# A change to a kernel

A Trainium2 kernel in raw Bass. Each change is traced through the code before it is run; then its result is given, and at the end why.

## The inputs

From the reference program:

~~~python
kernel_name = 'mk_xattn_ffn_d2_seqx_r8_c143a3'
~~~

The reference program's inputs, by name, type and shape:

~~~text
x: float32 [2, 256, 128]
ctx_1024: float32 [2, 512, 128]
mask_BxS2_bf1: bool [2, 512]
L0_xattn_Wq: float32 [128, 128]
L0_xattn_Wk: float32 [128, 128]
L0_xattn_Wv: float32 [128, 128]
L0_xattn_Wo: float32 [128, 128]
L0_xattn_bo: float32 [128]
L0_ffn_W_router: float32 [128, 8]
L0_ffn_b_router: float32 [8]
L0_ffn_W1: float32 [8, 128, 512]
L0_ffn_b1: float32 [8, 512]
L0_ffn_W2: float32 [8, 512, 128]
L0_ffn_b2: float32 [8, 128]
L1_xattn_cos: float32 [512, 32]
L1_xattn_sin: float32 [512, 32]
L1_xattn_ln_lat_g: float32 [128]
L1_xattn_ln_lat_b: float32 [128]
L1_xattn_ln_ctx_g: float32 [128]
L1_xattn_ln_ctx_b: float32 [128]
L1_xattn_Wq: float32 [128, 1024]
L1_xattn_Wkv: float32 [128, 2048]
L1_xattn_Wo: float32 [1024, 128]
L1_xattn_bo: float32 [128]
L1_ffn_weight: float32 [128, 128]
L1_ffn_bias: float32 [128]
~~~

## The kernel

This version passes the check below. Parts that the changes do not touch are left out, as marked.

~~~python
import math
from contextlib import ExitStack
import numpy as np
import concourse.bass as bass
from concourse import mybir
P = 128
B, S, S2, D = 2, 256, 512, 128
T, C = B * S, B * S2
TT, CT = T // P, C // P
QT, KT = S // P, S2 // P
H = 16
DK0 = D // H
DK1 = 64
HALF = DK1 // 2
PAIRS = H // 2
G = H // 4
E, FF, FT = 8, 4 * D, 4
NPART = 3
STACK = NPART * DK0
MASK_ROW = NPART * STACK
MAX_ROW = MASK_ROW + NPART
ALL_ROWS = MAX_ROW + NPART
NEG = 1.0e10
EPS = 1e-5
# ... lines 25 to 33 stand in the diff
    ctx = ExitStack()
    with ctx:
        def sb(name, shape, dt=f32):
            return ctx.enter_context(nc.sbuf_tensor(name, shape, dt))
        def over(name, shape, dt, offset):
            return nc.alloc_sbuf_tensor_at(name, shape, dt, offset=offset)
        def next_at():
            return (nc.sbuf_base + 31) // 32 * 32
        def sem(name):
            return ctx.enter_context(nc.semaphore(name))
# ... lines 44 to 48 left out
        Ks = reg_k[:, :].bitcast(bf16).rearrange("p (b h t) -> p b h t", b=B, h=H)
        kst0 = over("kst0", [P, H, S2], f32r, reg_k_at)
        reg_q = sb("reg_q", [P, 4096])
        Qs = reg_q[:, :].bitcast(bf16).rearrange("p (b h t) -> p b h t", b=B, h=H)
        rk1 = reg_q[:, :].rearrange("p (g h t) -> p g h t", g=G, h=2)
        wo1 = reg_q[:, 0:PAIRS * D].rearrange("p (a d) -> p a d", a=PAIRS)
# ... lines 55 to 58 left out
        qz = reg_p[:, 0:512].rearrange("p (t d) -> p t d", t=TT)
# ... lines 60 to 62 left out
        kf = reg_z[:, 0:1024]
        qf = reg_z[:, 1024:1536]
        res = reg_z[:, 1536:2048]
        res2 = res[:, 0:S]
        kparts = reg_z[:, 2048:2048 + 768].bitcast(bf16).rearrange("p (j t) -> p j t", j=NPART)
        qparts = reg_z[:, 2816:2816 + 384].bitcast(bf16).rearrange("p (j t) -> p j t", j=NPART)
        kparts1 = reg_z[:, 3200:3200 + 768].bitcast(bf16).rearrange("p (j t) -> p j t", j=NPART)
        reg_y = sb("reg_y", [P, 384])
        qparts1 = reg_y[:, :].bitcast(bf16).rearrange("p (j t) -> p j t", j=NPART)
        o0 = reg_z[:, 0:2048].rearrange("p (g q) -> p g q", g=B * G)
        hT = reg_z[:, 2048:4096].rearrange("p (r f t) -> p r f t", r=2, f=FT)
        oT1 = reg_z[:, :].rearrange("p (b a t) -> p b a t", b=B, a=PAIRS)
        w1_at = next_at()
        w1 = sb("w1", [P, E, FF])
# ... lines 77 to 82 stand in the diff
        ctx_tok = sb("ctx_tok", [P, CT, D])
        wq1 = ctx_tok[:, :, :].rearrange("p c d -> p (c d)")
        ctxT = sb("ctxT", [P, C])
        x = sb("x", [P, TT, D])
        xb = sb("xb", [P, TT, D])
        xb_flat = xb[:, :, :].rearrange("p t d -> p (t d)")
        y = sb("y", [P, TT, D])
        yT = sb("yT", [P, T])
        l0w = sb("l0w", [P, 4, D])
        wk1_at = next_at()
        wk1 = sb("wk1", [P, 2 * G, P])
# ... lines 94 to 96 left out
        reg_r = sb("reg_r", [P, 2 * S2])
        cosT, sinT = reg_r[:, 0:S2], reg_r[:, S2:2 * S2]
        qq = [over(f"qq{i}", [P, 2, 2 * S], f32r, at) for i, at in enumerate((wk1_at, reg_r_at))]
        maskb = sb("maskb", [P, C], u8)
# ... lines 101 to 113 stand in the diff
        tri = sb("tri", [P, E, E])
        mhalf = sb("mhalf", [P, 1])
        onesb = sb("onesb", [NPART, S2], bf16)
        done_col = sb("done_col", [P, 1])
        st = sb("st", [P, CT + TT, 6])
        mv = sb("mv", [P, CT + TT, 2])
        ve = sb("ve", [P, CT + TT])
        rstd = sb("rstd", [P, CT + TT])
        shift = sb("shift", [P, CT])
        nmax = sb("nmax", [P, 2 * B, QT * H // 2])
# ... lines 124 to 136 left out
        wgt = sb("wgt", [P, TT, E])
        qw = sb("qw", [P, 2, D], bf16)
        sc = sb("sc", [P, 8])
        st2 = [ctx.enter_context(nc.psum_tensor(f"st{i}", [P, 1024], f32)) for i in range(2)]
# ... lines 141 to 149 stand in the diff
        stats = sem("stats")
        pow_done = sem("pow_done")
        dve_step = sem("dve_step")
        normed = sem("normed")
# ... lines 154 to 160 stand in the diff
        stack = [sem(f"stack{b}") for b in range(B)]
        ctx_shift, ctx_normed = sem("ctx_shift"), sem("ctx_normed")
        ctxn = sem("ctxn")
        v1_ps, v1_sb = sem("v1_ps"), sem("v1_sb")
        mx_ps, mx_done = sem("mx_ps"), sem("mx_done")
        misc_ps, misc_done = sem("misc_ps"), sem("misc_done")
        mt_parts = sem("mt_parts")
        max_rows = [sem(f"max_rows{q}") for q in range(2 * B)]
        st_ps, st_exp = sem("st_ps"), sem("st_exp")
        clipped, summed = sem("clipped"), sem("summed")
        pv0, o0_sb = sem("pv0"), sem("o0_sb")
        yT_sb = sem("yT_sb")
        rt_lg, rt_ex, rt_w = sem("rt_lg"), sem("rt_ex"), sem("rt_w")
        h_ps, h_sb, y_ps, y_acc = sem("h_ps"), sem("h_sb"), sem("y_ps"), sem("y_acc")
        rot_m, rkey_sb = sem("rot_m"), sem("rkey_sb")
        kh_sb, kl_sb = sem("kh_sb"), sem("kl_sb")
        kst_out = [[sem(f"kst{b}_out{i}") for i in range(2)] for b in range(B)]
        xbias, x_new = sem("xbias"), sem("x_new")
        q1_ps, qh_sb, ql_sb = sem("q1_ps"), sem("qh_sb"), sem("ql_sb")
        pv1, o1_sb = sem("pv1"), sem("o1_sb")
        sc_ps, sc_sb = sem("sc_ps"), sem("sc_sb")
        qz_sb, qz_ps, qzT_sb, f_ps, fin = (sem(n) for n in ("qz_sb", "qz_ps", "qzT_sb", "f_ps", "fin"))
# ... lines 183 to 200 stand in the diff
        for u in range(UNITS):
            order.append(("st", u))
            next_maxima(1)
# ... lines 204 to 249 left out
        order += [("w1p", 0, 3), ("o1", UNITS // 2 - 1), ("w1p", 3, PAIRS - 1), ("w1o", 1)]
        misc = {}
        norm = {}
        for item in order:
# ... lines 254 to 260 stand in the diff
            i -= G
            return kround[:, 2 * (i % 2):2 * (i % 2) + 2, :], rk1[:, i // 2 * 2:i // 2 * 2 + 2, i % 2, :]
        def stacked(b, h):
            return kst0[:, h, :] if b == 0 else kst1[h // (H // 2)][:, h % (H // 2), :]
# ... lines 265 to 267 left out
                return kst0[r:r + HALF, 4 * g + j:4 * g + j + 5:4, :].bitcast(f32)
            return kst1[g // 2][r:r + HALF, j:j + 5:4, :].bitcast(f32)
        @block.sync
# ... lines 271 to 296 stand in the diff
                    sp.dma_start(Ks[i * STACK:(i + 1) * STACK, b, :, :].rearrange("p h t -> p (h t)"),
                                 k_scr[b].rearrange("d j h t -> (d j) (h t)")).then_inc(stack[b], 16)
                sp.wait_ge(scr_q[b], 16)
                for i in range(NPART):
                    sp.dma_start(Qs[i * STACK:(i + 1) * STACK, b, :, :].rearrange("p h t -> p (h t)"),
                                 q_scr[b, i].rearrange("(d h) t -> d (h t)", h=H)[:, None, :]
                                 .broadcast_to([DK0, NPART, H * S])).then_inc(stack[b], 16)
            for q in range(2 * B):
                b, h0 = q // 2, 8 * (q % 2)
                sp.wait_ge(mt_parts, q + 1)
# ... lines 307 to 313 stand in the diff
                sp.wait_ge(kl_sb, 2 * i + 2)
                for half in range(2):
                    for part in range(2):
# ... lines 317 to 320 left out
            sp.wait_ge(h_ps, B * E * FT)
            sp.wait_ge(y_ps, B * E)
            for i in range(G):
                sp.wait_ge(kl_sb, G + i + 1)
                for part in range(2):
                    for j in range(4):
                        sp.dma_start(stacked_half(1, i // 2 * 2, j, part, i % 2),
# ... lines 328 to 336 stand in the diff
            steps = [0]
            def link(ins):
                steps[0] += 1
                ins.then_inc(pool_step, 1)
                pool.wait_ge(pool_step, steps[0])
# ... lines 342 to 347 stand in the diff
                                         base=0, pattern=[[-1, P]], channel_multiplier=1))
            link(nc.gpsimd.tensor_copy(identb[:, :], ident[:, :]))
            nc.gpsimd.affine_select(out=tri[:, :, :], in_=tri[:, :, :], compare_op=ALU.is_ge, fill=0.0,
                                    base=-1, pattern=[[1, E], [-1, E]], channel_multiplier=0).then_inc(consts, 1)
            pool.wait_ge(consts, 1)
            powers = [0]
            def power(tiles, first=CT):
                powers[0] += 1
# ... lines 356 to 362 stand in the diff
            link(nc.gpsimd.tensor_tensor(mval[:, 1, :], mval[:, 0, :], mpart[:, 0, :], ALU.subtract))
# ... lines 364 to 387 stand in the diff
                kind = item[0]
                if kind == "mt":
                    pool.wait_ge(misc_done, misc[item])
                    dst = maxpart[:, item[1], :, :]
                    link(nc.gpsimd.tensor_copy(dst[:, 1, :], maxres[:, :]))
                    nc.gpsimd.tensor_tensor(dst[:, 2, :], maxres[:, :], dst[:, 1, :], ALU.subtract).then_inc(mt_parts, 1)
# ... lines 394 to 396 left out
                elif kind == "ln1":
                    _, b, i = item
# ... lines 399 to 412 left out
                elif kind == "s1":
# ... lines 414 to 421 left out
                    nc.gpsimd.tensor_tensor(sums[:, u % 4, :], half_sums[:, 0, :], half_sums[:, 1, :],
                                            ALU.add).then_inc(summed, 1)
                elif kind == "w1o":
# ... lines 425 to 427 left out
                    nc.gpsimd.tensor_tensor(xb[:, b * QT:(b + 1) * QT, :], x[:, b * QT:(b + 1) * QT, :],
                                            bias2[:, None, :].broadcast_to([P, QT, D]), ALU.add).then_inc(xbias, 1)
        @block.scalar
        def _(act):
            def load(dst, src, s):
# ... lines 433 to 463 stand in the diff
                last = nc.scalar.activation(ctx_tok[:, c, :], ctx_tok[:, c, :], ACT.Identity, scale=rstd[:, c:c + 1],
                                            bias=shift[:, c:c + 1])
# ... lines 466 to 476 stand in the diff
                    values(item[1])
                elif kind == "st":
                    u = item[1]
                    act.wait_ge(st_ps, u + 1)
# ... lines 481 to 494 stand in the diff
                    act.wait_ge(pv0, g + 1)
                    if g == 0:
                        act.wait_ge(stack[1], 16 * 2 * NPART)
                    nc.scalar.activation(o0[:, g, :], bank[6][:, 0:S], ACT.Copy).then_inc(o0_sb, 1)
# ... lines 499 to 529 left out
                elif kind == "s1":
# ... lines 531 to 537 left out
                    nc.scalar.activation(prob[:, u % RING1, :], st2[u % 2][:, :], ACT.Exp,
                                         scale=DK1 ** -0.5).then_inc(st_exp, 1)
        @block.vector
        def _(dve):
            steps = [0]
            def link(ins):
                steps[0] += 1
                ins.then_inc(dve_step, 1)
                dve.wait_ge(dve_step, steps[0])
            norms = [0]
            def norm_stats(src, first, tiles, at=CT):
                for t in range(tiles):
                    last = nc.vector.bn_stats(st[:, at + t, :], src[:, first + t, :])
                link(last)
                for t in range(tiles):
                    last = nc.vector.bn_aggr(mv[:, at + t, :], st[:, at + t, :])
# ... lines 554 to 599 stand in the diff
                if kind == "mx":
# ... lines 601 to 608 stand in the diff
                    src = bank[7][0:H, 0:P]
                    dst = maxpart[:, q, :, :]
# ... lines 611 to 613 left out
                    nc.vector.tensor_tensor(maxres[:, :], src, dst[:, 0, :], ALU.subtract).then_inc(misc_done, 1)
# ... lines 615 to 700 left out
                        dve.wait_ge(y_acc, n + 1)
                        nc.vector.tensor_copy(done_col[:, :], x[:, b * QT, 0:1]).then_inc(x_new, 1)
# ... lines 703 to 709 stand in the diff
                    take(item)
                    nc.vector.tensor_tensor(r[:, 0, 1, :], bank[7], sinT, ALU.mult)
                    nc.vector.tensor_tensor(r[:, 1, 0, :], bank[7], cosT, ALU.mult).then_inc(misc_done, 1)
                    nc.vector.tensor_tensor(r[:, 0, 0, :], bank[6], cosT, ALU.mult)
                    nc.vector.tensor_tensor(r[:, 1, 1, :], bank[6], sinT, ALU.mult).then_inc(rot_m, 1)
                elif kind == "ks":
                    i = item[1]
                    dve.wait_ge(kh_sb, i + 1)
                    rounded, rest = key_parts(i)
# ... lines 719 to 763 left out
            nc.vector.scalar_tensor_tensor(out=qz[:, :, :], in0=bank[6].rearrange("p (t d) -> p t d", t=TT),
                                           scalar=sc[:, 7:8], in1=xb[:, :, :], op0=ALU.mult, op1=ALU.add).then_inc(fin, 1)
        @block.tensor
        def _(pe):
            def mm(o, l, r, start=True, stop=True):
                return nc.tensor.matmul(o, l, r, start=start, stop=stop)
            def transposes(src, first, tiles, dst):
                for t in range(tiles):
# ... lines 772 to 807 stand in the diff
                if item in misc:
                    free(item)
                if kind == "v1":
                    values(item[1])
# ... lines 812 to 830 stand in the diff
                    u = item[1]
                    b, h = u // H, u % H
# ... lines 833 to 839 stand in the diff
                        last = mm(st2[u % 2][:, k * S:(k + 1) * S], Ks[0:ALL_ROWS, b, h, k * P:(k + 1) * P], Qs[0:ALL_ROWS, b, h, :])
                    last.then_inc(st_ps, 1)
                elif kind == "pv":
                    _, g, k = item
                    b = g // G
                    if k == 0:
                        pe.wait_ge(st_exp, 4 * g + 4)
                        pe.wait_ge(o0_sb, g + 1)
# ... lines 848 to 872 left out
                elif kind in ("yt", "l1t"):
                    b = item[1]
                    pe.wait_ge(normed, norm[("wo", b) if kind == "yt" else ("ln1", b, 2)])
# ... lines 876 to 882 stand in the diff
                elif kind == "wt":
                    b = item[1]
                    pe.wait_ge(rt_w, b + 1)
                    for t in range(QT):
                        last = nc.tensor.transpose(bank[7][0:E, t * P:(t + 1) * P], wgt[:, b * QT + t, :], ident[:, :])
# ... lines 888 to 893 stand in the diff
                elif kind == "hid":
                    n = item[1]
                    b, e = n // E, n % E
                    if n == 0:
                        pe.wait_ge(st_exp, UNITS)
                        pe.wait_ge(in_w1, 16)
                    if n % E == 0:
                        pe.wait_ge(misc_done, misc[("yt", b)])
# ... lines 902 to 1018 left out
def kernel(**inputs):
    import concourse.bacc as bacc
    from concourse.bass_utils import run_bass_kernel_spmd
    v = {n: np.asarray(a) for n, a in inputs.items()}
# ... lines 1023 to 1050 stand in the diff
~~~

## The check

Each version is built for the chip and then run in the instruction-level simulator with its race detector on. The run must end, and the outputs must be finite and agree with the reference within bounds. A version can fail by a data race, a semaphore race, a deadlock, NaN or inf, wrong values, a read of memory that it has not written, or a refusal by the build. The simulator fills memory that was never written with NaN and refuses most reads of bytes that still belong to an earlier tile.

## Change 1, to the kernel above

~~~diff
--- before.py
+++ after.py
@@ -25,9 +25,11 @@
 CLIP = 11.0
 RING = 8
 RING1 = 6
-EARLY = 4
 UNITS = B * H
 MAGIC = 1.5 * 2.0 ** 23
+SMALL = 4 * D + E * FT + 2 * E
+ZROWS = DK0 + 1
+MXRING = 6
 def build(nc, a, out):
     f32, f32r, bf16, u8 = mybir.dt.float32, mybir.dt.float32r, mybir.dt.bfloat16, mybir.dt.uint8
     ALU, ACT, AX = mybir.AluOpType, mybir.ActivationFunctionType, mybir.AxisListType
@@ -77,6 +79,10 @@
         w2_at = next_at()
         w2 = sb("w2", [P, E, FT, D])
         wv1 = reg_p[:, 7168:8192]
+        kz = over("kz", [P, G, S2], f32, w1_at)
+        qz0 = over("qz0", [P, G, S], f32, w1_at + 4 * G * S2)
+        wz = over("wz", [P, 2, G, P], f32, w1_at + 4 * G * (S2 + S))
+        zmask = over("zmask", [P, S2], f32, w2_at)
         kst1 = [over(f"kst1_{i}", [P, H // 2, S2], f32r, at) for i, at in enumerate((w1_at, w2_at))]
         v1 = sb("v1", [P, CT, H * DK1])
         v0 = sb("v0", [P, CT, H, DK0 + 1])
@@ -101,13 +107,13 @@
         mask16 = sb("mask16", [16, C // 16], u8)
         mval = sb("mval", [16, 2, C // 16])
         mpart = sb("mpart", [16, NPART, C // 16], bf16)
-        bias0, bias1, bias2 = (sb(n, [P, D]) for n in ("bias0", "bias1", "bias2"))
+        small = sb("small", [P, SMALL])
+        bias0, bias1, bias2, wf = (small[:, i * D:(i + 1) * D] for i in range(4))
+        b1 = small[:, 4 * D:4 * D + E * FT].rearrange("p (e f) -> p e f", e=E)
+        wr, brow = small[:, 4 * D + E * FT:4 * D + E * FT + E], small[:, 4 * D + E * FT + E:SMALL]
         lncol = sb("lncol", [P, 4])
-        wr = sb("wr", [P, E])
-        brow = sb("brow", [P, E])
-        b1 = sb("b1", [P, E, FT])
         b2 = sb("b2", [E, D])
-        wf = sb("wf", [P, D])
+        row = sb("row", [P, 6])
         ident = sb("ident", [P, P])
         identb = sb("identb", [P, P], bf16)
         ones = sb("ones", [P, P])
@@ -141,9 +147,12 @@
         b4, b5, b6, b7 = (ctx.enter_context(nc.psum_tensor(f"b{i}", [P, 512], f32)) for i in (4, 5, 6, 7))
         bank = [st2[0][:, 0:512], st2[0][:, 512:1024], st2[1][:, 0:512], st2[1][:, 512:1024],
                 b4[:, :], b5[:, :], b6[:, :], b7[:, :]]
-        in_x, in_w0, in_ctxT0, in_ctxT1, in_mask, in_maskb, in_ctx, in_cols, in_wv, in_rope, in_wk, in_small, in_w1, in_w2, \
-            in_wq, in_wo = (sem("in_" + n) for n in (
-                "x", "w0", "ctxT0", "ctxT1", "mask", "maskb", "ctx", "cols", "wv", "rope", "wk", "small", "w1", "w2", "wq", "wo"))
+        in_x0, in_x1, in_w0, in_w0v, in_ctxT0, in_ctxT1, in_mask, in_maskb, in_ctx, in_cols, in_wv, in_rope, in_wk, in_small, \
+            in_b2, in_w1, in_w2, in_wq, in_wo = (sem("in_" + n) for n in (
+                "x0", "x1", "w0", "w0v", "ctxT0", "ctxT1", "mask", "maskb", "ctx", "cols", "wv", "rope", "wk", "small",
+                "b2", "w1", "w2", "wq", "wo"))
+        row_sb, wz_zero, wz_sb = sem("row_sb"), sem("wz_zero"), sem("wz_sb")
+        kz_ps, kz_sb, qz0_ps, qz0_sb = sem("kz_ps"), sem("kz_sb"), sem("qz0_ps"), sem("qz0_sb")
         consts = sem("consts")
         ones_set, in_ones = sem("ones_set"), sem("in_ones")
         pool_step = sem("pool_step")
@@ -154,7 +163,7 @@
         tr = sem("tr")
         k0_ps, q0_ps, v0_ps = sem("k0_ps"), sem("q0_ps"), sem("v0_ps")
         q0_f, v0_sb = sem("q0_f"), sem("v0_sb")
-        kf_sb, parts, parts1 = sem("kf_sb"), sem("parts"), sem("parts1")
+        kf_sb, parts = sem("kf_sb"), sem("parts")
         mparts = sem("mparts")
         scr_k, scr_q = [sem(f"scr_k{b}") for b in range(B)], [sem(f"scr_q{b}") for b in range(B)]
         scr_m, mask_rows = sem("scr_m"), sem("mask_rows")
@@ -183,18 +192,39 @@
         stored = sem("stored")
         block = ctx.enter_context(nc.Block())
         order = []
-        maxima = [("mx", q, i) for q in range(2 * B) for i in range(H)]
+        maxima = [("mx", g // 2, 8 * (g % 2) + 2 * j + t) for g in range(G) for t in range(QT) for j in range(4)]
+        maxima += [("mx", q, i) for q in range(B, 2 * B) for i in range(H)]
         def next_maxima(n):
             for _ in range(min(n, len(maxima))):
                 order.append(maxima.pop(0))
-                if order[-1][2] == 1 and order[-1][1]:
-                    order.append(("mt", order[-1][1] - 1))
-            if order[-1][0] == "st" and ("mt", 2 * B - 1) not in order:
-                order.append(("mt", 2 * B - 1))
-        for n in range(EARLY, 2 * CT):
-            next_maxima(2)
-            order.append(("v1", n))
-        next_maxima(3 * H // 2 + 2 - 2 * (2 * CT - EARLY))
+                if order[-1] == ("mx", 2, 3):
+                    order.append(("mt", 1))
+                elif order[-1] == ("mx", 3, 3):
+                    order.append(("mt", 2))
+            if order[-1] == ("st", H):
+                order.append(("mt", 3))
+        values_left = list(range(2 * CT))
+        v1_bank, v1_after = {}, {}
+        bank_user = {6: None, 7: None}
+        def next_values(n, at):
+            for _ in range(n):
+                v = values_left.pop(0)
+                v1_bank[v], v1_after[v] = at, bank_user[at]
+                bank_user[at] = ("v1", v)
+                order.append(("v1", v))
+                at = 13 - at
+        for burst in range(2 * G):
+            order.extend(maxima.pop(0) for _ in range(4))
+            if burst == 1:
+                order.append(("ctx",))
+            if burst == 4:
+                next_values(1, 6)
+                mt_after = bank_user[7]
+                order.append(("mt", 0))
+                bank_user[7] = ("mt", 0)
+            elif burst >= 2:
+                next_values(2 if burst < 6 else 3, 7 if burst == 7 else 6)
+        next_values(len(values_left), 6)
         tail = [[("t1", b * QT), ("t1", b * QT + 1), ("t2", b), ("wo", b), ("yt", b), ("rt", b), ("wt", b), ("b2", b)]
                 for b in range(B)]
         tail_at = dict(zip((20, 21, 22, 24, 27, 29), tail[0]))
@@ -254,7 +284,9 @@
             if item[0] in ("mt", "t1", "t2", "wo", "yt", "rt", "wt", "b2", "kp", "l1t", "w1o"):
                 misc[item] = len(misc) + 1
             if item[0] in ("wo", "w1o") or item[0] == "ln1" and item[2]:
-                norm[item] = 2 + len(norm)
+                norm[item] = 3 + len(norm)
+        def mx_bank(n):
+            return n % MXRING if n < UNITS else 4 + n % 2
         def key_parts(i):
             if i < G:
                 return rot[:, i, :, 1, :], rot[:, i, :, 0, :]
@@ -271,26 +303,33 @@
         def _(sp):
             def load(dst, src, s):
                 sp.dma_start(dst, src).then_inc(s, 16)
-            load(x[:, :, :], a["x"].rearrange("t p d -> p t d"), in_x)
-            load(l0w[:, :, :], a["l0w"].rearrange("n p d -> p n d"), in_w0)
+            load(x[:, 0:QT, :], a["x"][:, 0:QT, :], in_x0)
+            load(l0w[:, 0:2, :], a["l0w"][:, 0:2, :], in_w0)
             load(ctxT[:, 0:S2], a["ctxT"][:, 0:S2], in_ctxT0)
+            load(x[:, QT:TT, :], a["x"][:, QT:TT, :], in_x1)
+            load(ctx_tok[:, :, :], a["ctx"], in_ctx)
             load(ctxT[:, S2:2 * S2], a["ctxT"][:, S2:2 * S2], in_ctxT1)
-            load(ctx_tok[:, :, :], a["ctx"].rearrange("t p d -> p t d"), in_ctx)
+            load(l0w[:, 2:4, :], a["l0w"][:, 2:4, :], in_w0v)
+            load(wv1, a["wv1"], in_wv)
+            sp.wait_ge(ones_set, 1)
+            sp.dma_start(Ks[MAX_ROW:ALL_ROWS, :, :, :].rearrange("j b h n -> j (b h) n"),
+                         onesb[:, None, :].broadcast_to([NPART, B * H, S2])).then_inc(in_ones, 16)
+            sp.dma_start(Qs[MASK_ROW:MAX_ROW, :, :, :].rearrange("j b (g h) n -> j (b g) (h n)", h=2),
+                         onesb[:, None, :].broadcast_to([NPART, B * H // 2, S2])).then_inc(in_ones, 16)
             sp.wait_ge(mparts, 1)
             sp.dma_start(m_scr.rearrange("j (p n) -> p j n", p=16), mpart[:, :, :]).then_inc(scr_m, 16)
             for b in range(B):
                 kp = kparts if b == 0 else kparts1
                 qp = qparts if b == 0 else qparts1
-                done = parts if b == 0 else parts1
                 for j in range(NPART):
-                    sp.wait_ge(done, j + 1)
+                    sp.wait_ge(parts, (NPART + 1) * b + j + 1)
                     sp.dma_start(k_scr[b, :, j], kp[:, j, :]).then_inc(scr_k[b], 16)
                 if b == 0:
                     sp.wait_ge(scr_m, 16)
                     for c in range(B):
                         sp.dma_start(Ks[MASK_ROW:MASK_ROW + NPART, c, :, :],
                                      m_scr[:, None, c * S2:(c + 1) * S2].broadcast_to([NPART, H, S2])).then_inc(mask_rows, 16)
-                sp.wait_ge(done, NPART + 1)
+                sp.wait_ge(parts, (NPART + 1) * (b + 1))
                 sp.dma_start(q_scr[b].rearrange("i p t -> p i t"), qp).then_inc(scr_q[b], 16)
                 sp.wait_ge(scr_k[b], 16 * NPART)
                 for i in range(NPART):
@@ -307,7 +346,7 @@
                 for j in range(NPART):
                     sp.dma_start(Qs[MAX_ROW + j:MAX_ROW + j + 1, b, h0:h0 + 8, :].rearrange("j h (t n) -> j (h t) n", t=QT),
                                  maxpart[:, q, j, :]).then_inc(max_rows[q], 16)
-            sp.wait_ge(tr, 3)
+            sp.wait_ge(tr, 4)
             sp.dma_start(wq1, a["wq1"]).then_inc(in_wq, 16)
             sp.wait_ge(st_ps, UNITS)
             for i in range(G // 2):
@@ -328,9 +367,9 @@
                                      key_parts(G + i)[part][HALF * j:HALF * (j + 1), :, :]).then_inc(kst_out[1][i % 2], 16)
             for i in range(2):
                 sp.wait_ge(kst_out[1][i], 16 * 8)
-            sp.dma_start(wo1, a["wo1"].rearrange("(a p) d -> p a d", p=P)).then_inc(in_wo, 16)
+            sp.dma_start(wo1, a["wo1"]).then_inc(in_wo, 16)
             sp.wait_ge(fin, 1)
-            sp.dma_start(out.rearrange("t p d -> p t d"), qz[:, :, :]).then_inc(stored, 16)
+            sp.dma_start(out, qz[:, :, :]).then_inc(stored, 16)
             sp.wait_ge(stored, 16)
         @block.gpsimd
         def _(pool):
@@ -342,6 +381,7 @@
             nc.gpsimd.memset(onesb[:, :], 1.0).then_inc(ones_set, 1)
             nc.gpsimd.memset(mhalf[:, :], -0.5)
             nc.gpsimd.memset(ones[:, :], 1.0)
+            nc.gpsimd.memset(wz[:, :, :, :], 0.0).then_inc(wz_zero, 1)
             nc.gpsimd.memset(tri[:, :, :], 1.0)
             link(nc.gpsimd.memset(ident[:, :], 0.0))
             link(nc.gpsimd.affine_select(out=ident[:, :], in_=ident[:, :], compare_op=ALU.not_equal, fill=1.0,
@@ -356,7 +396,7 @@
                 pool.wait_ge(stats, powers[0])
                 nc.gpsimd.tensor_tensor(rstd[:, first:first + tiles], ve[:, first:first + tiles],
                                         mhalf[:, :].broadcast_to([P, tiles]), ALU.pow).then_inc(pow_done, 1)
-            power(TT)
+            power(QT)
             pool.wait_ge(in_mask, 16)
             link(nc.gpsimd.tensor_scalar(mval[:, 0, :], mask16[:, :], NEG, NEG, ALU.mult, ALU.subtract))
             link(nc.gpsimd.tensor_copy(mpart[:, 0, :], mval[:, 0, :]))
@@ -364,24 +404,29 @@
             link(nc.gpsimd.tensor_copy(mpart[:, 1, :], mval[:, 1, :]))
             nc.gpsimd.tensor_tensor(mpart[:, 2, :], mval[:, 1, :], mpart[:, 1, :], ALU.subtract).then_inc(mparts, 1)
             pool.wait_ge(mparts, 1)
+            power(QT, CT + QT)
             link(nc.gpsimd.memset(v0[:, :, :, DK0:DK0 + 1], 1.0))
-            power(CT, 0)
             done_parts = [0]
             def part(ins):
                 done_parts[0] += 1
-                ins.then_inc(parts1, 1)
-                pool.wait_ge(parts1, done_parts[0])
-            pool.wait_ge(kf_sb, 2)
-            part(nc.gpsimd.tensor_copy(kparts1[:, 0, :], kf[:, S2:2 * S2]))
-            link(nc.gpsimd.tensor_tensor(xb_flat, kf[:, S2:2 * S2], kparts1[:, 0, :], ALU.subtract))
-            part(nc.gpsimd.tensor_copy(kparts1[:, 1, :], xb_flat))
-            part(nc.gpsimd.tensor_tensor(kparts1[:, 2, :], xb_flat, kparts1[:, 1, :], ALU.subtract))
-            pool.wait_ge(q0_f, 1)
-            link(nc.gpsimd.tensor_copy(qparts1[:, 0, :], qf[:, S:2 * S]))
-            link(nc.gpsimd.tensor_tensor(xb_flat[:, 0:S], qf[:, S:2 * S], qparts1[:, 0, :], ALU.subtract))
-            link(nc.gpsimd.tensor_copy(qparts1[:, 1, :], xb_flat[:, 0:S]))
-            part(nc.gpsimd.tensor_tensor(qparts1[:, 2, :], xb_flat[:, 0:S], qparts1[:, 1, :], ALU.subtract))
-            pool.wait_ge(in_small, 16 * 8)
+                ins.then_inc(parts, 1)
+                pool.wait_ge(parts, done_parts[0])
+            for b in range(B):
+                kp, qp = (kparts, qparts) if b == 0 else (kparts1, qparts1)
+                keys, queries, rest = kf[:, b * S2:(b + 1) * S2], qf[:, b * S:(b + 1) * S], xb_flat[:, 0:S]
+                pool.wait_ge(kf_sb, b + 1)
+                part(nc.gpsimd.tensor_copy(kp[:, 0, :], keys))
+                link(nc.gpsimd.tensor_tensor(xb_flat, keys, kp[:, 0, :], ALU.subtract))
+                part(nc.gpsimd.tensor_copy(kp[:, 1, :], xb_flat))
+                part(nc.gpsimd.tensor_tensor(kp[:, 2, :], xb_flat, kp[:, 1, :], ALU.subtract))
+                pool.wait_ge(q0_f, b + 1)
+                link(nc.gpsimd.tensor_copy(qp[:, 0, :], queries))
+                link(nc.gpsimd.tensor_tensor(rest, queries, qp[:, 0, :], ALU.subtract))
+                link(nc.gpsimd.tensor_copy(qp[:, 1, :], rest))
+                part(nc.gpsimd.tensor_tensor(qp[:, 2, :], rest, qp[:, 1, :], ALU.subtract))
+                if b == 0:
+                    power(CT, 0)
+            pool.wait_ge(in_small, 16)
             nc.gpsimd.tensor_tensor(xb[:, :, :], x[:, :, :], bias0[:, None, :].broadcast_to([P, TT, D]),
                                     ALU.add).then_inc(xbias, 1)
             for item in order:
@@ -433,31 +478,36 @@
                 act.dma_start(dst, src).then_inc(s, 16)
             load(maskb[:, :], a["mask"].broadcast_to([P, C]), in_maskb)
             load(mask16[:, :], a["mask"].rearrange("a (p n) -> (a p) n", p=16), in_mask)
-            load(lncol[:, :], a["lncol"], in_cols)
-            load(wv1, a["wv1"], in_wv)
-            act.wait_ge(ones_set, 1)
-            act.dma_start(Ks[MAX_ROW:ALL_ROWS, :, :, :].rearrange("j b h n -> j (b h) n"),
-                          onesb[:, None, :].broadcast_to([NPART, B * H, S2])).then_inc(in_ones, 16)
-            act.dma_start(Qs[MASK_ROW:MAX_ROW, :, :, :].rearrange("j b (g h) n -> j (b g) (h n)", h=2),
-                          onesb[:, None, :].broadcast_to([NPART, B * H // 2, S2])).then_inc(in_ones, 16)
-            for dst, name in ((bias0, "bias0"), (brow, "brow"), (bias1, "bias1"), (bias2, "bias2")):
-                load(dst[:, :], a[name].broadcast_to([P, dst.shape[1]]), in_small)
-            load(wr[:, :], a["wr"], in_small)
-            load(b1[:, :, :], a["b1"], in_small)
-            load(b2[:, :], a["b2"], in_small)
-            load(wf[:, :], a["wf"], in_small)
+            act.wait_ge(wz_zero, 1)
+            act.wait_ge(in_w0, 16)
+            for i in range(2):
+                last = nc.scalar.activation(wz[:, i, :, :].rearrange("p g (j r) -> p g j r", r=32)[:, :, :, 0:DK0],
+                                            l0w[:, i, :].rearrange("p (d g j) -> p g j d", g=G, j=4), ACT.Copy)
+            last.then_inc(wz_sb, 1)
             def values(n):
                 act.wait_ge(v1_ps, n + 1)
-                nc.scalar.activation(v1[:, n // 2, 512 * (n % 2):512 * (n % 2) + 512], bank[n % 4],
+                nc.scalar.activation(v1[:, n // 2, 512 * (n % 2):512 * (n % 2) + 512], bank[v1_bank[n]],
                                      ACT.Copy).then_inc(v1_sb, 1)
             act.wait_ge(tr, 1)
-            nc.scalar.activation(yT[:, :], bank[7], ACT.Copy).then_inc(yT_sb, 1)
+            nc.scalar.activation(yT[:, 0:S], bank[7][:, 0:S], ACT.Copy).then_inc(yT_sb, 1)
+            act.wait_ge(row_sb, 1)
+            for i in range(2):
+                act.wait_ge(qz0_ps, i + 1)
+                nc.scalar.activation(qz0[:, 2 * i:2 * i + 2, :], bank[6 + i].rearrange("p (g q) -> p g q", g=2), ACT.Identity,
+                                     scale=1.0 / math.sqrt(DK0), bias=row[:, 3:4]).then_inc(qz0_sb, 1)
             act.wait_ge(q0_ps, 1)
-            nc.scalar.activation(qf, bank[6], ACT.Copy, scale=1.0 / math.sqrt(DK0)).then_inc(q0_f, 1)
+            nc.scalar.activation(qf[:, 0:S], bank[5][:, 0:S], ACT.Copy, scale=1.0 / math.sqrt(DK0)).then_inc(q0_f, 1)
+            act.wait_ge(tr, 2)
+            nc.scalar.activation(yT[:, S:2 * S], bank[6][:, 0:S], ACT.Copy).then_inc(yT_sb, 1)
+            act.wait_ge(q0_ps, 2)
+            nc.scalar.activation(qf[:, S:2 * S], bank[7][:, 0:S], ACT.Copy, scale=1.0 / math.sqrt(DK0)).then_inc(q0_f, 1)
+            load(lncol[:, :], a["lncol"], in_cols)
+            load(small[:, :], a["small"], in_small)
+            load(b2[:, :], a["b2"], in_b2)
             for i in range(2):
                 act.wait_ge(v0_ps, i + 1)
                 nc.scalar.activation(v0[:, 4 * i:4 * i + 4, :, 0:DK0],
-                                     bank[2 + i].rearrange("p (c h d) -> p c h d", c=4, h=H),
+                                     bank[6 + i].rearrange("p (c h d) -> p c h d", c=4, h=H),
                                      ACT.Copy).then_inc(v0_sb, 1)
             act.wait_ge(ctx_shift, 1)
             for c in range(CT):
@@ -466,11 +516,9 @@
             last.then_inc(ctx_normed, 1)
             act.wait_ge(in_cols, 16)
             for i in range(2):
-                act.wait_ge(tr, 2 + i)
-                nc.scalar.activation(ctxT[:, 512 * i:512 * i + 512], bank[i], ACT.Identity,
+                act.wait_ge(tr, 3 + i)
+                nc.scalar.activation(ctxT[:, 512 * i:512 * i + 512], bank[6 + i], ACT.Identity,
                                      scale=lncol[:, 2:3], bias=lncol[:, 3:4]).then_inc(ctxn, 1)
-            for n in range(EARLY):
-                values(n)
             for item in order:
                 kind = item[0]
                 if kind == "v1":
@@ -481,14 +529,15 @@
                     if u >= RING:
                         act.wait_ge(pv0, u // 4 - 1)
                     if u == 1:
-                        load(w1[:, :, :], a["w1"].rearrange("e p f -> p e f"), in_w1)
+                        act.wait_ge(mx_done, UNITS)
+                        load(w1[:, :, :], a["w1"], in_w1)
                     elif u == 6:
-                        load(w2[:, :, :, :], a["w2"].rearrange("e (f p) d -> p e f d", p=P), in_w2)
+                        act.wait_ge(kz_sb, G)
+                        load(w2[:, :, :, :], a["w2"], in_w2)
                     elif u == 12:
                         load(wk1[:, :, :], a["wk1"].rearrange("p (n c) -> p n c", n=2 * G), in_wk)
-                    elif 16 <= u < 20:
-                        load(cosT[32 * (u - 16):32 * (u - 15), :], a["cosT"], in_rope)
-                        load(sinT[32 * (u - 16):32 * (u - 15), :], a["sinT"], in_rope)
+                    elif u == 16:
+                        load(reg_r[:, :], a["rope"], in_rope)
                     nc.scalar.activation(prob[:, u % RING, :], st2[u % 2][:, :], ACT.Exp).then_inc(st_exp, 1)
                 elif kind == "pv" and item[2] == KT - 1:
                     g = item[1]
@@ -554,46 +603,47 @@
                 link(last)
                 nc.vector.tensor_scalar_add(ve[:, at:at + tiles], mv[:, at:at + tiles, 1], EPS).then_inc(stats, 1)
                 norms[0] += 1
-            def norm_apply(dst, src, first, tiles):
-                dve.wait_ge(pow_done, norms[0])
+            def norm_apply(dst, src, first, tiles, at=CT, power=None):
+                dve.wait_ge(pow_done, power or norms[0])
                 for t in range(tiles):
-                    last = nc.vector.tensor_scalar(dst[:, first + t, :], src[:, first + t, :], mv[:, CT + t, 0:1],
-                                                   rstd[:, CT + t:CT + t + 1], ALU.subtract, ALU.mult)
+                    last = nc.vector.tensor_scalar(dst[:, first + t, :], src[:, first + t, :], mv[:, at + t, 0:1],
+                                                   rstd[:, at + t:at + t + 1], ALU.subtract, ALU.mult)
                 last.then_inc(normed, 1)
             def layer_norm(dst, src, first, tiles):
                 norm_stats(src, first, tiles)
                 norm_apply(dst, src, first, tiles)
-            done_parts = [0]
-            def part(ins):
-                done_parts[0] += 1
-                ins.then_inc(parts, 1)
-                dve.wait_ge(parts, done_parts[0])
             def take(item):
                 dve.wait_ge(misc_ps, misc[item])
-            dve.wait_ge(in_x, 16)
-            norm_stats(x, 0, TT)
-            norm_apply(y, x, 0, TT)
+            dve.wait_ge(consts, 1)
+            strip = ident[:, :].rearrange("p (j r) -> p j r", r=32)
+            nc.vector.tensor_reduce(row[:, 3:4], strip[:, :, DK0], AX.X, ALU.add)
+            nc.vector.tensor_reduce(row[:, 4:5], strip[:, :, DK0 + 1], AX.X, ALU.add)
+            link(nc.vector.tensor_reduce(row[:, 5:6], strip[:, :, 0:DK0], AX.XY, ALU.add))
+            nc.vector.scalar_tensor_tensor(out=row[:, 0:1], in0=row[:, 3:4], scalar=NEG, in1=row[:, 5:6],
+                                           op0=ALU.mult, op1=ALU.add)
+            nc.vector.scalar_tensor_tensor(out=row[:, 1:2], in0=row[:, 3:4], scalar=-NEG, in1=row[:, 4:5],
+                                           op0=ALU.mult, op1=ALU.add)
+            nc.vector.tensor_tensor(row[:, 2:3], row[:, 3:4], row[:, 4:5], ALU.add).then_inc(row_sb, 1)
+            dve.wait_ge(in_x0, 16)
+            norm_stats(x, 0, QT)
             dve.wait_ge(in_maskb, 16)
+            dve.wait_ge(row_sb, 1)
+            link(nc.vector.tensor_scalar(zmask[:, :], maskb[:, 0:S2], row[:, 0:1], row[:, 1:2], ALU.mult, ALU.add))
+            norm_apply(y, x, 0, QT)
+            dve.wait_ge(in_x1, 16)
+            norm_stats(x, QT, QT, at=CT + QT)
             dve.wait_ge(k0_ps, 1)
             nc.vector.tensor_tensor(kf[:, 0:S2], bank[4], maskb[:, 0:S2], ALU.mult).then_inc(kf_sb, 1)
-            dve.wait_ge(kf_sb, 1)
-            part(nc.vector.tensor_copy(kparts[:, 0, :], kf[:, 0:S2]))
-            link(nc.vector.tensor_tensor(res, kf[:, 0:S2], kparts[:, 0, :], ALU.subtract))
-            part(nc.vector.tensor_copy(kparts[:, 1, :], res))
-            part(nc.vector.tensor_tensor(kparts[:, 2, :], res, kparts[:, 1, :], ALU.subtract))
-            dve.wait_ge(q0_f, 1)
-            link(nc.vector.tensor_copy(qparts[:, 0, :], qf[:, 0:S]))
-            link(nc.vector.tensor_tensor(res2, qf[:, 0:S], qparts[:, 0, :], ALU.subtract))
-            link(nc.vector.tensor_copy(qparts[:, 1, :], res2))
-            part(nc.vector.tensor_tensor(qparts[:, 2, :], res2, qparts[:, 1, :], ALU.subtract))
+            for g in range(G):
+                dve.wait_ge(kz_ps, g + 1)
+                nc.vector.scalar_tensor_tensor(out=kz[:, g, :], in0=bank[g], scalar=row[:, 2:3], in1=zmask[:, :],
+                                               op0=ALU.add, op1=ALU.mult).then_inc(kz_sb, 1)
+                if g == 1:
+                    norm_apply(y, x, QT, QT, at=CT + QT)
             dve.wait_ge(in_ctx, 16)
             norm_stats(ctx_tok, 0, CT, at=0)
             dve.wait_ge(k0_ps, 2)
-            nc.vector.tensor_tensor(kf[:, S2:2 * S2], bank[5], maskb[:, S2:2 * S2], ALU.mult).then_inc(kf_sb, 1)
-            dve.wait_ge(pow_done, 2)
-            nc.vector.scalar_tensor_tensor(out=shift[:, :], in0=mv[:, 0:CT, 0], scalar=-1.0, in1=rstd[:, 0:CT],
-                                           op0=ALU.mult, op1=ALU.mult).then_inc(ctx_shift, 1)
-            nc.vector.memset(bank[6], 0.0).then_inc(o0_sb, 1)
+            nc.vector.tensor_tensor(kf[:, S2:2 * S2], bank[4], maskb[:, S2:2 * S2], ALU.mult).then_inc(kf_sb, 1)
             mx = 0
             for item in order:
                 kind = item[0]
@@ -601,8 +651,15 @@
                     _, q, i = item
                     mx += 1
                     dve.wait_ge(mx_ps, mx)
-                    nc.vector.tensor_reduce(nmax[:, q, i:i + 1], bank[4 + mx % 2], AX.X, ALU.max,
+                    nc.vector.tensor_reduce(nmax[:, q, i:i + 1], bank[mx_bank(mx - 1)], AX.X, ALU.max,
                                             negate=True).then_inc(mx_done, 1)
+                    if mx == UNITS:
+                        dve.wait_ge(v1_sb, 2 * CT)
+                        nc.vector.memset(bank[6], 0.0).then_inc(o0_sb, 1)
+                elif kind == "ctx":
+                    dve.wait_ge(pow_done, 3)
+                    nc.vector.scalar_tensor_tensor(out=shift[:, :], in0=mv[:, 0:CT, 0], scalar=-1.0, in1=rstd[:, 0:CT],
+                                                   op0=ALU.mult, op1=ALU.mult).then_inc(ctx_shift, 1)
                 elif kind == "mt":
                     q = item[1]
                     take(item)
@@ -703,7 +760,7 @@
                 elif kind == "kp":
                     n = item[1]
                     if n == 0:
-                        dve.wait_ge(in_rope, 16 * 8)
+                        dve.wait_ge(in_rope, 16)
                     if n >= G:
                         dve.wait_ge(kst_out[0][(n - G) // 2], 16 * 16)
                     r = rot[:, n % G, :, :, :]
@@ -772,36 +829,45 @@
                     last = nc.tensor.transpose(dst[:, t * P:(t + 1) * P], src[:, first + t, :], ident[:, :])
                 return last
             def values(n):
-                if n >= 4:
-                    pe.wait_ge(v1_sb, n - 3)
-                mm(bank[n % 4], ctxT[:, (n // 2) * P:(n // 2 + 1) * P],
+                if v1_after[n] == ("mt", 0):
+                    pe.wait_ge(misc_done, misc["mt", 0])
+                elif v1_after[n]:
+                    pe.wait_ge(v1_sb, v1_after[n][1] + 1)
+                mm(bank[v1_bank[n]], ctxT[:, (n // 2) * P:(n // 2 + 1) * P],
                    wv1[:, 512 * (n % 2):512 * (n % 2) + 512]).then_inc(v1_ps, 1)
             def free(item):
                 if misc[item] > 1:
                     pe.wait_ge(misc_done, misc[item] - 1)
+            def key_strips(g):
+                mm(bank[g], wz[:, 1, g, :], ctxT[:, 0:S2]).then_inc(kz_ps, 1)
+            def query_strips(i):
+                for g in (2 * i, 2 * i + 1):
+                    last = mm(bank[6 + i][:, g % 2 * S:(g % 2 + 1) * S], wz[:, 0, g, :], yT[:, 0:S])
+                last.then_inc(qz0_ps, 1)
             pe.wait_ge(in_w0, 16)
             pe.wait_ge(in_ctxT0, 16)
             mm(bank[4], l0w[:, 1, :], ctxT[:, 0:S2]).then_inc(k0_ps, 1)
+            pe.wait_ge(wz_sb, 1)
+            key_strips(0)
             pe.wait_ge(consts, 1)
             pe.wait_ge(normed, 1)
-            transposes(y, 0, TT, bank[7]).then_inc(tr, 1)
+            transposes(y, 0, QT, bank[7]).then_inc(tr, 1)
+            key_strips(1)
+            pe.wait_ge(yT_sb, 1)
+            query_strips(0)
+            query_strips(1)
+            mm(bank[5][:, 0:S], l0w[:, 0, :], yT[:, 0:S]).then_inc(q0_ps, 1)
+            key_strips(2)
+            key_strips(3)
+            pe.wait_ge(normed, 2)
+            pe.wait_ge(qz0_sb, 1)
+            transposes(y, QT, QT, bank[6]).then_inc(tr, 1)
             pe.wait_ge(in_ctxT1, 16)
-            mm(bank[5], l0w[:, 1, :], ctxT[:, S2:2 * S2]).then_inc(k0_ps, 1)
-            pe.wait_ge(yT_sb, 1)
-            mm(bank[6], l0w[:, 0, :], yT[:, :]).then_inc(q0_ps, 1)
-            for i in range(2):
-                for c in range(4):
-                    ct = 4 * i + c
-                    last = mm(bank[2 + i][:, c * D:(c + 1) * D], ctxT[:, ct * P:(ct + 1) * P], l0w[:, 2, :])
-                last.then_inc(v0_ps, 1)
-            pe.wait_ge(ctx_normed, 1)
-            for i in range(2):
-                transposes(ctx_tok, 4 * i, 4, bank[i]).then_inc(tr, 1)
-            pe.wait_ge(in_wv, 16)
-            pe.wait_ge(v0_sb, 2)
-            pe.wait_ge(ctxn, 2)
-            for n in range(EARLY):
-                values(n)
+            pe.wait_ge(kf_sb, 1)
+            mm(bank[4], l0w[:, 1, :], ctxT[:, S2:2 * S2]).then_inc(k0_ps, 1)
+            pe.wait_ge(yT_sb, 2)
+            pe.wait_ge(qz0_sb, 2)
+            mm(bank[7][:, 0:S], l0w[:, 0, :], yT[:, S:2 * S]).then_inc(q0_ps, 1)
             mx = 0
             for item in order:
                 kind = item[0]
@@ -812,19 +878,45 @@
                 elif kind == "mx":
                     _, q, i = item
                     b, h, t = q // 2, 8 * (q % 2) + i // 2, i % 2
-                    if q % 2 == 0 and i == 0:
-                        if b == 0:
+                    mx += 1
+                    if b == 0:
+                        r = 32 * (h % 4)
+                        if mx == 1:
+                            pe.wait_ge(kz_sb, G)
+                            pe.wait_ge(qz0_sb, 2)
+                        elif mx == 5:
                             pe.wait_ge(kf_sb, 2)
-                            pe.wait_ge(mask_rows, 16 * B)
-                            pe.wait_ge(in_ones, 16 * 2)
+                            pe.wait_ge(q0_f, 1)
+                        if mx > MXRING:
+                            pe.wait_ge(mx_done, mx - MXRING)
+                        mm(bank[mx_bank(mx - 1)], qz0[r:r + ZROWS, h // 4, t * P:(t + 1) * P],
+                           kz[r:r + ZROWS, h // 4, :]).then_inc(mx_ps, 1)
+                        continue
+                    if mx == UNITS + 1:
                         pe.wait_ge(stack[b], 16 * 2 * NPART)
-                    mx += 1
-                    if mx > 2:
-                        pe.wait_ge(mx_done, mx - 2)
-                    mm(bank[4 + mx % 2], Qs[0:MAX_ROW, b, h, t * P:(t + 1) * P], Ks[0:MAX_ROW, b, h, :]).then_inc(mx_ps, 1)
+                    pe.wait_ge(mx_done, mx - 2)
+                    mm(bank[mx_bank(mx - 1)], Qs[0:MAX_ROW, b, h, t * P:(t + 1) * P], Ks[0:MAX_ROW, b, h, :]).then_inc(mx_ps, 1)
+                elif kind == "ctx":
+                    pe.wait_ge(in_w0v, 16)
+                    for i in range(2):
+                        pe.wait_ge(yT_sb if i == 0 else q0_f, 2)
+                        for c in range(4):
+                            ct = 4 * i + c
+                            last = mm(bank[6 + i][:, c * D:(c + 1) * D], ctxT[:, ct * P:(ct + 1) * P], l0w[:, 2, :])
+                        last.then_inc(v0_ps, 1)
+                    pe.wait_ge(ctx_normed, 1)
+                    for i in range(2):
+                        pe.wait_ge(v0_sb, i + 1)
+                        transposes(ctx_tok, 4 * i, 4, bank[6 + i]).then_inc(tr, 1)
+                    pe.wait_ge(in_wv, 16)
+                    pe.wait_ge(ctxn, 2)
                 elif kind == "mt":
                     q = item[1]
                     pe.wait_ge(mx_done, (q + 1) * H)
+                    if q == 0:
+                        pe.wait_ge(v1_sb, mt_after[1] + 1)
+                    elif q == 1:
+                        pe.wait_ge(v1_sb, 2 * CT)
                     nc.tensor.transpose(bank[7][0:H, 0:P], nmax[:, q, :],
                                         ident[:, :]).then_inc(misc_ps, 1)
                 elif kind == "st":
@@ -833,7 +925,10 @@
                     if u % 8 == 0:
                         pe.wait_ge(max_rows[u // 8], 16 * NPART)
                     if u == 0:
-                        pe.wait_ge(v1_sb, 2 * CT)
+                        pe.wait_ge(mx_done, UNITS)
+                        pe.wait_ge(mask_rows, 16 * B)
+                        pe.wait_ge(in_ones, 16 * 2)
+                        pe.wait_ge(stack[0], 16 * 2 * NPART)
                     if u >= 2:
                         pe.wait_ge(st_exp, u - 1)
                     for k in range(KT):
@@ -876,7 +971,7 @@
                     transposes(y, b * QT, QT, bank[7]).then_inc(misc_ps, 1)
                 elif kind == "rt":
                     b = item[1]
-                    pe.wait_ge(in_small, 16 * 8)
+                    pe.wait_ge(in_small, 16)
                     for t in range(QT):
                         last = mm(bank[7][:, t * E:(t + 1) * E], yT[:, (b * QT + t) * P:(b * QT + t + 1) * P], wr[:, :])
                     last.then_inc(misc_ps, 1)
@@ -888,6 +983,7 @@
                     last.then_inc(misc_ps, 1)
                 elif kind == "b2":
                     b = item[1]
+                    pe.wait_ge(in_b2, 16)
                     for t in range(QT):
                         last = mm(bank[7][:, t * D:(t + 1) * D], wT[:, (b * QT + t) * P:(b * QT + t + 1) * P], b2[:, :])
                     last.then_inc(misc_ps, 1)
@@ -1023,28 +1119,29 @@
     dh = np.arange(D).reshape(H, DK0).T.reshape(-1)
     wkv = v["L1_xattn_Wkv"]
     wk = wkv[:, :H * DK1].reshape(D, G, 4, 2, 32).transpose(0, 1, 3, 2, 4).reshape(D, H * DK1)
+    small = np.concatenate(
+        [np.broadcast_to(v[n].reshape(1, D), (P, D)) for n in ("L0_xattn_bo", "L1_xattn_bo", "L1_ffn_bias")]
+        + [v["L1_ffn_weight"].T, v["L0_ffn_b1"].reshape(E, FT, P).transpose(2, 0, 1).reshape(P, E * FT), v["L0_ffn_W_router"],
+           np.broadcast_to(v["L0_ffn_b_router"].reshape(1, E), (P, E))], axis=1)
     arrays = {
-        "x": v["x"].reshape(TT, P, D),
-        "ctx": v["ctx_1024"].reshape(CT, P, D),
+        "x": v["x"].reshape(TT, P, D).transpose(1, 0, 2),
+        "ctx": v["ctx_1024"].reshape(CT, P, D).transpose(1, 0, 2),
         "ctxT": v["ctx_1024"].reshape(C, D).T,
         "mask": v["mask_BxS2_bf1"].reshape(1, C).view(np.uint8),
-        "l0w": np.stack([v["L0_xattn_Wq"].T[:, dh], v["L0_xattn_Wk"].T[:, dh], v["L0_xattn_Wv"].T, v["L0_xattn_Wo"].T]),
-        "bias0": v["L0_xattn_bo"].reshape(1, D),
-        "bias1": v["L1_xattn_bo"].reshape(1, D),
-        "bias2": v["L1_ffn_bias"].reshape(1, D),
-        "brow": v["L0_ffn_b_router"].reshape(1, E),
+        "l0w": np.stack([v["L0_xattn_Wq"].T[:, dh], v["L0_xattn_Wk"].T[:, dh], v["L0_xattn_Wv"].T, v["L0_xattn_Wo"].T], axis=1),
+        "small": small,
         "lncol": np.stack([v["L1_xattn_ln_" + n] for n in ("lat_g", "lat_b", "ctx_g", "ctx_b")], axis=1),
-        "wr": v["L0_ffn_W_router"], "w1": v["L0_ffn_W1"], "w2": v["L0_ffn_W2"],
-        "b1": v["L0_ffn_b1"].reshape(E, FT, P).transpose(2, 0, 1), "b2": v["L0_ffn_b2"],
-        "cosT": v["L1_xattn_cos"].T, "sinT": v["L1_xattn_sin"].T,
-        "wq1": v["L1_xattn_Wq"], "wk1": wk, "wv1": wkv[:, H * DK1:], "wo1": v["L1_xattn_Wo"],
-        "wf": v["L1_ffn_weight"].T,
+        "w1": v["L0_ffn_W1"].transpose(1, 0, 2), "w2": v["L0_ffn_W2"].reshape(E, FT, P, D).transpose(2, 0, 1, 3),
+        "b2": v["L0_ffn_b2"],
+        "rope": np.concatenate([np.concatenate([v["L1_xattn_" + n].T] * 4, axis=0) for n in ("cos", "sin")], axis=1),
+        "wq1": v["L1_xattn_Wq"], "wk1": wk, "wv1": wkv[:, H * DK1:],
+        "wo1": v["L1_xattn_Wo"].reshape(PAIRS, P, D).transpose(1, 0, 2),
     }
     arrays = {n: np.ascontiguousarray(a) for n, a in arrays.items()}
     nc = bacc.Bacc("TRN2", target_bir_lowering=False, num_devices=1)
     aps = {n: nc.dram_tensor("in_" + n, a.shape, mybir.dt.from_np(a.dtype), kind="ExternalInput").ap()
            for n, a in arrays.items()}
-    out = nc.dram_tensor("out_0", (TT, P, D), mybir.dt.float32, kind="ExternalOutput").ap()
+    out = nc.dram_tensor("out_0", (P, TT, D), mybir.dt.float32, kind="ExternalOutput").ap()
     build(nc, aps, out)
     r = run_bass_kernel_spmd(nc, [{"in_" + n: a for n, a in arrays.items()}], core_ids=[0])
-    return r.results[0]["out_0"].reshape(B, S, D)
+    return r.results[0]["out_0"].transpose(1, 0, 2).reshape(B, S, D)
~~~

### Trace

1. The diff, in order.
   - Constants: `EARLY` goes; `SMALL`, `ZROWS`, `MXRING` come.
   - `kz`, `qz0`, `wz` lie over `w1`; `zmask` over `w2`. `small` replaces seven tensors; `row` is new.
   - Loads split over `in_x0/in_x1`, `in_w0/in_w0v`, `in_b2`; new `row_sb`, `wz_*`, `kz_*`, `qz0_*`; `parts1` goes.
   - `order`: 32 early maxima in bursts, `("ctx",)`, values in banks 6/7, new `mt` places; `norm` starts at 3.
   - SP takes the ones DMAs and `tr` 4. Pool zeroes `wz`, runs three powers and makes all parts.
   - ACT builds `wz`, `qz0`, two `yT` and two `qf` halves, and gates the w1/w2 loads.
   - DVE builds `row`, `zmask`, `kz`. PE has strips, six maxima banks and moved waits. The host rearranges arrays and `out`.

2. Overlay bytes. `kz` is 4·512·4 = 8192, `qz0` 4096 from offset 8192, `wz` 4096 from 4·4·768 = 12288. The end is 16384, exactly `w1`'s 8·512·4. `zmask` is 2048 bytes inside `w2`. `small` has 512+32+16 = 560 words; the removed tensors had 384+8+8+32+128 = 560. Growth is `row`, 24 bytes.

3. Do the w1/w2 loads overwrite live bytes? w1 waits `mx_done` 32; each count follows a maxima matmul, and the strip matmuls reading `wz` came earlier on PE, which the Trainium skill's TensorE page says completes matmuls in program order. w2 waits `kz_sb` 4, after the last `zmask` read. Both are covered.

4. Values of `row`. Column 3 is 1 where p%32 = 8, column 4 where it is 9, column 5 below 8; `link` orders these before their readers. `zmask` is mask on data rows, NEG·mask−NEG on row 8, 1 on row 9. `kz = (bank + row2)·zmask` gives k·mask and the mask term. `qz0` gives q/sqrt(8) and 1 on row 8. The product over 9 rows is the masked score. `wz` spare columns are zero from the memset, ordered by `wz_zero`. Its source view `(d g j)` matches h = 4g+j, and PE uses `h // 4`, `32 * (h % 4)`. Row starts 0, 32, 64, 96 are legal; VectorE takes one PSUM tensor input here.

5. Index of maxima: i = 8(g%2)+2j+t, q = g//2 gives h = 4g+j, i%2 = t. The first 16 are q 0, the next 16 q 1, so `(q + 1) * H` still counts right.

6. Start-up hang? DVE needs `consts` (Pool waits for nothing outside before it), then `pow_done` 1. PE does key strip 0 after `wz_sb`, then waits `normed` 1. DVE at g = 1 waits `pow_done` 2; Pool's second power precedes its parts and needs only `stats` 2 and `in_mask`. PE waits `normed` 2 after strips 2 and 3. Pool's third power needs `stats` 3, after `kz_ps` 4 and `in_ctx`. ACT follows qz0, qf, second yT, second qf in PE's order. No cycle.

7. Start-up banks. Bank 7: transpose, `yT_sb` 1, `query_strips(1)`, `qz0_sb` 2, second query matmul, `q0_f` 2, v0. Bank 6: strips, `qz0_sb` 1, transposes, `yT_sb` 2, v0, `v0_sb` 1, context transposes. Bank 4: `kf_sb` 1, then `kf_sb` 2 before maximum 5. Bank 5: `q0_f` 1 before maximum 6. Banks 0–3 wait `kz_sb` 4. Different row tiles of one burst write different banks, and reuse waits `mx_done` mx−6.

8. Change of ring at maximum 33: bank 4, last used by n = 28 (maximum 29); the wait is 31. Maximum 34 takes bank 5, last used by 30; the wait is 32. Both hold.

9. Value banks by hand. v0@6, v1@7, v2@6, v3@7, v4@6, mt0@7 after v3 (`v1_sb` 4), v5@6, v6@7 after `misc_done` 1, v7@6, v8@7, v9@6, v10@7, v11@6, v12@7, v13@6, v14@7, v15@6. Every wait names the previous user. Does DVE's `v1_sb` 16 wait after maximum 32 hang? PE's remaining values wait only `v1_sb`, so no. The bank 6 memset then precedes `pv` through `o0_sb`; mt1 waits `v1_sb` 16.

10. `("ctx",)`: ACT waits v0 before `ctx_shift`; DVE reaches it after eight maxima, PE too. ctxT is overwritten only after `tr` 3/4, past the v0 matmuls. `tr` totals 4, matching SP. v0's ones column is memset and linked before the third power, so `pow_done` 3 orders it.

11. Removed `v1_sb` and `stack` waits. `st` 0 now waits `mx_done` 32, masks, ones and `stack[0]`. b = 1 maxima come after `st` 0, with `stack[1]`. `prob` over `wv1`? `st_ps` follows every value matmul on PE. v1 readers follow mt1's wait.

12. Are mt2 and mt3 placed in time? The printed loop has one `next_maxima(1)` per u, yet lines 204 to 249 are left out. The old list had 26 of 64 maxima before `st` 0 and needed the 50th before `st` 16, which one per u (42) misses; so the hidden lines add more. The new needs are 36 before `st` 8 and 52 before `st` 16, i.e. 20 added where the old needed 24. mt3 needs an empty list at `("st", 16)`: two per u gives 32 by u = 15. Not printed, but consistent with the old counts.

13. Parts. Pool counts 1–4 then 5–8; SP waits 4b+j+1 and 4(b+1). `xb_flat` reuse follows waited instructions, and `xbias` comes later. `norm` 3 is the third `normed` increment.

14. Host: x, ctx, l0w, w1, w2, wo1, rope (four copies of 32 rows) and `out` invert the old rearrangements; `small` is ordered bias0, bias1, bias2, wf, b1, wr, brow as sliced. `in_small` 16, `in_b2` and `in_rope` 16 match one DMA each.

15. No fault is found. The riskiest access is the w1 load over `kz`/`qz0`, closed by `act.wait_ge(mx_done, UNITS)`; the residual doubt is mt3's placement in hidden lines. The forecast is a pass.

Verdict before the run: it passes the check (chance of passing: 85 in 100).

### Result

The version passed the check. It also gave the right result on a Trainium2 chip.

## Why change 1 passed

A near version failed with a data race:

~~~text
RaceCondition: Single-core race (core 0)
WRITE(y) without proper synchronization with prior op READ(y) which is PE instruction #337, but this WRITE is only synchronized with PE instructions through #308.
Prior Instruction I-2313 :  PE Matmult wait:S[normed]>=2 out=[dt.float32@b7_set:[[512, 128], [1, 128]]] in=[dt.float32@ident_set:[[128, 128], [1, 128]], dt.float32@y_set:[[512, 128], [1, 128]]] start_tensor_calc=True stop_tensor_calc=True is_transpose=True tile_size=(128, 128) tile_position=(0, 0) 
[cut]
~~~

From that version to this one:

~~~diff
--- before.py
+++ after.py
@@ -285,5 +285,5 @@
                 misc[item] = len(misc) + 1
             if item[0] in ("wo", "w1o") or item[0] == "ln1" and item[2]:
-                norm[item] = 2 + len(norm)
+                norm[item] = 3 + len(norm)
         def mx_bank(n):
             return n % MXRING if n < UNITS else 4 + n % 2
~~~

The easiest place to break is the base of the `normed` counts. The old start made one `norm_apply` over `TT` tiles. The change makes two, `norm_apply(y, x, 0, QT)` and `norm_apply(y, x, QT, QT, at=CT + QT)`, each ending in `last.then_inc(normed, 1)`. Two increments are spent before `order`, so its first norm item is the third; `norm[item] = 3 + len(norm)` says so.

The near version keeps `2 + len(norm)`, one too low. `pe.wait_ge(normed, norm[("wo", b) if kind == "yt" ...])` then asks for 2, already met by the start-up halves. The message shows that transpose: `S[normed]>=2`, reading `y`, writing `b7`. The start-up wait for 2 feeds `bank[6]`, so this is the `yt` transpose of b = 0. Its read of `y` is unordered with a write of `y`, likely the `("wo", 0)` norm on DVE; the message does not name the writer, and those lines are left out. The old kernel was protected because its single start-up increment made 2 the right base.

The rule comes from the code and the message: where nothing clears or lowers the semaphore, a wait meant for one increment must count every earlier increment of that semaphore. The near version on a chip: not run; the transposes could read `y` too early.

The trace in hindsight. The forecast was right. Step 13 decided it: "`norm` 3 is the third `normed` increment" is the fact the near version breaks, though the trace gave it one clause, did not list the two start-up increments there, and named the w1 load as riskiest instead. Recounted: the 16384-byte overlay end, 560 words of `small`, the value banks, maxima 33 and 34 waiting for 31 and 32, and 20 maxima against 24 before `st` 16. Step 12 rested on left-out lines, and "two per u" was a guess. The pass settles that the hidden lines place `mt` 1 to 3 soon enough in the simulator; the good chip result agrees.

To carry over. When a change splits one start-up operation into several that each increment a shared semaphore, recount every later wait computed from a base, such as `3 + len(norm)`, and check that the earlier increments alone cannot meet it.
